# A change to a kernel

A Trainium2 kernel in raw Bass. Each change is traced through the code before it is run; then its result is given, and at the end why.

## The inputs

From the reference program:

~~~python
kernel_name = 'mk_dlrm_tower_d1_rec_r8_74e773'
~~~

The reference program's inputs, by name, type and shape:

~~~text
dense_ctx: float32 [2048, 16]
ids: int32 [2048, 32]
tbl_0: float32 [125000, 64]
tbl_1: float32 [1000, 64]
tbl_2: float32 [1250, 64]
tbl_3: float32 [1000, 64]
tbl_4: float32 [12500, 64]
tbl_5: float32 [12500, 64]
tbl_6: float32 [12500, 64]
tbl_7: float32 [125000, 64]
tbl_8: float32 [12500, 64]
tbl_9: float32 [12500, 64]
tbl_10: float32 [12500, 64]
tbl_11: float32 [1000, 64]
tbl_12: float32 [1250, 64]
tbl_13: float32 [1250, 64]
tbl_14: float32 [12500, 64]
tbl_15: float32 [1250, 64]
tbl_16: float32 [1250, 64]
tbl_17: float32 [1000, 64]
tbl_18: float32 [1250, 64]
tbl_19: float32 [1000, 64]
tbl_20: float32 [1250, 64]
tbl_21: float32 [1000, 64]
tbl_22: float32 [1000, 64]
tbl_23: float32 [12500, 64]
tbl_24: float32 [1000, 64]
tbl_25: float32 [12500, 64]
tbl_26: float32 [1250, 64]
tbl_27: float32 [1000, 64]
tbl_28: float32 [1000, 64]
tbl_29: float32 [1250, 64]
tbl_30: float32 [1250, 64]
tbl_31: float32 [1000, 64]
W_top1: float32 [512, 512]
b_top1: float32 [512]
W_top2: float32 [512, 256]
b_top2: float32 [256]
W_top3: float32 [256, 1]
L0_rec_kernel: float32 [64, 496, 64]
~~~

## The kernel

This version passes the check below.

~~~python
from contextlib import ExitStack
import numpy as np
import concourse.bass as bass
from concourse import mybir
BATCH = 2048
FIELDS = 32
EMBED = 64
DENSE = 16
HID1 = 512
HID2 = 256
P = 128
PARTS = [512, 768, 768]
WIDE = max(PARTS)
BANK = 512
SLOT = 2 * BANK
SLOTS = 3
STEPS = FIELDS - 1
PAIRS = FIELDS // 2
STAGES = 4
PAIR_SLOTS = PAIRS + 1
FEEDS = 3
AHEAD = 1
PRODUCT_COLS = 8 * WIDE
PREP_AHEAD = 4
MLP_FROM, MLP_PER_STEP, TURN_AT, SPLIT_AT = 2, 2, 1, 3
GROUP = 4
K_COLS = FIELDS * EMBED
PREP = 1024
F32 = mybir.dt.float32
F32R = mybir.dt.float32r
I32 = mybir.dt.int32
ALU = mybir.AluOpType
ACTF = mybir.ActivationFunctionType
PART_AT = [sum(PARTS[:n]) for n in range(len(PARTS))]
CHUNKS = [-(-w // BANK) for w in PARTS]
CHUNK = [w // c for w, c in zip(PARTS, CHUNKS)]
BLOCKS = [w // P for w in PARTS]
PER_BANK = [BANK // w for w in CHUNK]
BUNDLE = [2 * b // c for b, c in zip(PER_BANK, CHUNKS)]
RING = [PRODUCT_COLS // w // GROUP * GROUP for w in PARTS]
assert sum(PARTS) == BATCH and max(CHUNKS) <= 2
def tiles_of(j):
    return (j + 1) // 2
def tiles_until(j):
    return sum(tiles_of(s) for s in range(1, j + 1))
TILES = tiles_until(STEPS)
SUM_ROWS = TILES * 2
KTILES = SUM_ROWS // P
KTILE = TILES // KTILES
GROUPS = TILES // GROUP
PREPS = TILES * P // (2 * PREP)
assert SUM_ROWS == HID1 and SUM_ROWS % P == 0
def tile_number(n, j, p):
    return n * TILES + tiles_until(j - 1) + p
def pair_number(n, p):
    return n * PAIRS + p
def sums_until(n, g, c):
    return GROUPS * sum(CHUNKS[:n]) + g * CHUNKS[n] + c + 1
def pair_index(i, j):
    return i * (FIELDS - 1) - i * (i - 1) // 2 + (j - i - 1)
def sum_row(t):
    return t // KTILE, 32 * (t % GROUP) + 2 * (t % KTILE // GROUP)
def rows_of_top1():
    rows, spare = np.zeros(SUM_ROWS, np.int64), []
    for j in range(1, FIELDS):
        for p in range(tiles_of(j)):
            q, at = sum_row(tile_number(0, j, p))
            for s in range(2):
                if 2 * p + s < j:
                    rows[P * q + at + s] = pair_index(2 * p + s, j)
                else:
                    rows[P * q + at + s] = FIELDS * (FIELDS - 1) // 2 + len(spare)
                    spare.append(P * q + at + s)
    assert len(spare) == DENSE
    return rows, spare
def k_at(j):
    return P * tiles_until(j - 1)
def k_cols(j):
    return P * tiles_of(j)
def bundles_of(n, j):
    bundles, p = [], 0
    while p < tiles_of(j):
        size = 1
        while (size < BUNDLE[n] and p + size < tiles_of(j)
               and (tiles_until(j - 1) + p + size) % RING[n]
               and pair_number(n, p + size) % PAIR_SLOTS):
            size += 1
        bundles.append((p, size))
        p += size
    return bundles
def make_plan():
    steps = [(n, j) for n in range(len(PARTS)) for j in range(1, FIELDS)]
    def pair_for(s):
        if s < len(steps):
            n, j = steps[s]
            if j == 1 or j % 2 == 0:
                return n, j // 2
    plan, preps = [], [("prep", m) for m in range(PREPS)]
    plan += preps[:2]
    preps = preps[2:]
    for s in range(AHEAD + 1):
        if pair_for(s):
            plan += [("turn", *pair_for(s)), ("split", *pair_for(s))]
        if s < AHEAD:
            plan.append(("feed", *steps[s]))
    plan += [("load", *steps[s]) for s in range(FEEDS - 1)]
    waiting = []
    for n in range(len(PARTS)):
        sums = [(g, c) for g in range(GROUPS) for c in range(CHUNKS[n])]
        def sum_next():
            g, c = sums.pop(0)
            plan.append(("sum", n, g, c))
            if (g + 1) * GROUP % KTILE == 0:
                q = (g + 1) * GROUP // KTILE - 1
                plan.append(("z", n, q, c))
                if c == CHUNKS[n] - 1:
                    plan.append(("dense", n, q))
        starts = []
        for j in range(1, FIELDS):
            s = n * STEPS + j - 1
            if s + FEEDS - 1 < len(steps):
                plan.append(("load", *steps[s + FEEDS - 1]))
            if s + AHEAD < len(steps):
                plan.append(("feed", *steps[s + AHEAD]))
            while preps and k_at(min(j + PREP_AHEAD + 1, FIELDS)) > preps[0][1] * 2 * PREP:
                plan.append(preps.pop(0))
            if j >= MLP_FROM:
                for _ in range(MLP_PER_STEP):
                    if waiting:
                        plan.append(waiting.pop(0))
            bundles = bundles_of(n, j)
            last = len(bundles) - 1
            turned = pair_for(s + AHEAD + 1)
            for k, (p, size) in enumerate(bundles):
                starts.append(tiles_until(j - 1) + p)
                plan.append(("tile", n, j, p, size))
                while sums and len(starts) >= 4 and GROUP * (sums[0][0] + 1) <= starts[-2 - 2 * sums[0][1]]:
                    sum_next()
                if turned and k == min(TURN_AT, last):
                    plan.append(("turn", *turned))
                if turned and k == min(SPLIT_AT, last):
                    plan.append(("split", *turned))
        while sums:
            sum_next()
        for c in range(CHUNKS[n]):
            waiting += [("mlp", n, c, 1, m) for m in range(HID1 // P)]
            waiting += [("mlp", n, c, 2, m) for m in range(HID2 // P)]
            waiting += [("mlp", n, c, 3, 0), ("y", n, c)]
    return plan + waiting
PLAN = make_plan()
UNITS = [x[1:] for x in PLAN if x[0] == "mlp"]
SLOTTED = [x for x in PLAN if x[0] in ("tile", "turn", "mlp")]
SLOT_OF = {x: k for k, x in enumerate(SLOTTED)}
RESULTS = [x[1:] for x in PLAN if x[0] == "y"]
KEPT = [x[1:] for x in PLAN if x[0] == "z"]
def sum_bank(n, q, c):
    return c if CHUNKS[n] == 2 else q % 2
def tower_kernel(nc, dense_t, ids, tables, k_rec, w1, b1, w2, b2, w3, out):
    spare_in = [[(d, row) for d, row in enumerate(rows_of_top1()[1]) if row // P == q] for q in range(KTILES)]
    ctx = ExitStack()
    with ctx:
        def sb(name, shape, dt=F32):
            return ctx.enter_context(nc.sbuf_tensor(name, shape, dt))
        def sem(name):
            return ctx.enter_context(nc.semaphore(name))
        k_store = nc.dram_tensor("k_store", [P, TILES * P], F32, kind="Internal").ap()
        pair_emb = sb("pair_emb", [P, PAIR_SLOTS, WIDE])
        pair_hi = sb("pair_hi", [P, 2, WIDE], F32R)
        pair_lo = sb("pair_lo", [P, 2, WIDE], F32R)
        emb_hi = sb("emb_hi", [P, FEEDS, WIDE], F32R)
        emb_lo = sb("emb_lo", [P, FEEDS, WIDE], F32R)
        k_split = sb("k_split", [P, FEEDS, K_COLS], F32R)
        product = sb("product", [P, PRODUCT_COLS])
        stage = sb("stage", [P, STAGES, max(BLOCKS), 2, EMBED])
        zt = sb("zt", [P, KTILES, WIDE])
        h1 = sb("h1", [P, HID1 // P, max(CHUNK)])
        h2 = sb("h2", [P, HID2 // P, max(CHUNK)])
        w1_sb = sb("w1_sb", [P, KTILES, HID1])
        w2_sb = sb("w2_sb", [P, HID1 // P, HID2])
        w3_sb = sb("w3_sb", [P, HID2 // P])
        b1_sb = sb("b1_sb", [P, HID1 // P])
        b2_sb = sb("b2_sb", [P, HID2 // P])
        ids_sb = sb("ids_sb", [P, BATCH // P, FIELDS], I32)
        ident = sb("ident", [P, P])
        ones_sel = sb("ones_sel", [P, 62])
        y_sb = sb("y_sb", [1, 2, max(CHUNK)])
        free = WIDE - PARTS[0]
        prep_slots = -(-PREP // free)
        prep_cols = PREP // prep_slots
        assert 4 * prep_slots <= PAIRS and prep_cols * prep_slots == PREP and 2 * PREP <= KTILES * HID1
        def prep_raw(m):
            at = m % 2 * PREP
            return w1_sb[:, :, :].rearrange("p q n -> p (q n)")[:, at:at + PREP].rearrange("p (x n) -> p x n", n=prep_cols)
        def prep_part(part, m):
            at = (2 * part + m % 2) * prep_slots
            return pair_emb[:, at:at + prep_slots, PARTS[0]:PARTS[0] + prep_cols]
        products_ps = ctx.enter_context(nc.psum_tensor("products_ps", [P, SLOTS * SLOT], F32))
        sums_ps = ctx.enter_context(nc.psum_tensor("sums_ps", [P, 2, BANK], F32))
        def slot_ps(x):
            k, n = SLOT_OF[x] % SLOTS, x[1]
            pitch = CHUNK[n] if PER_BANK[n] > 1 else BANK
            return products_ps[:, k * SLOT:(k + 1) * SLOT].rearrange("p (x n) -> p x n", n=pitch)[:, :, 0:CHUNK[n]]
        def turned_at(n, p):
            at = SLOT_OF["turn", n, p] % SLOTS * SLOT
            return products_ps[:, at:at + PARTS[n]]
        ids_in = sem("ids_in")
        weights_in = sem("weights_in")
        consts = sem("consts")
        ident_cleared = sem("ident_cleared")
        sel_cleared = sem("sel_cleared")
        gathered = [sem(f"gathered{s}") for s in range(STAGES)]
        pair_turned = sem("pair_turned")
        pair_ready = sem("pair_ready")
        hi_ready = sem("hi_ready")
        lo_ready = sem("lo_ready")
        emb_fed = [sem(f"emb_fed{s}") for s in range(FEEDS)]
        own_fed = sem("own_fed")
        k_raw_in = [sem(f"k_raw_in{s}") for s in range(2)]
        k_hi_ready = sem("k_hi_ready")
        k_lo_ready = sem("k_lo_ready")
        k_stored = [sem(f"k_stored{s}") for s in range(2)]
        k_loaded = [sem(f"k_loaded{s}") for s in range(FEEDS)]
        tile_made = sem("tile_made")
        multiplied = sem("multiplied")
        summed = sem("summed")
        z_copied = sem("z_copied")
        dense_placed = [sem(f"dense_placed{q}") for q in range(KTILES)]
        unit_made = sem("unit_made")
        unit_kept = sem("unit_kept")
        y_out = [sem(f"y_out{s}") for s in range(2)]
        def gathers_until(n, p):
            r = pair_number(n, p)
            return sum(2 * BLOCKS[x // PAIRS] for x in range(r % STAGES, r + 1, STAGES))
        def step_number(n, j):
            return n * STEPS + j - 1
        def tiles_before_step(s):
            n, j = s // STEPS, s % STEPS + 1
            return n * TILES + tiles_until(j)
        def wait_pair_fed(engine, r):
            n, p = r // PAIRS, r % PAIRS
            for j in (2 * p, 2 * p + 1):
                if j >= 1:
                    s = step_number(n, j)
                    engine.wait_ge(emb_fed[s % FEEDS], 16 * 2 * (s // FEEDS + 1))
        def wait_stored(engine, m):
            for k in (m - 1, m):
                if k >= 0:
                    engine.wait_ge(k_stored[k % 2], 16 * 4 * (k // 2 + 1))
        block = ctx.enter_context(nc.Block())
        @block.sync
        def _(sp):
            def load_k_raw(m):
                if m >= 2:
                    sp.wait_ge(k_lo_ready, m - 1)
                sp.dma_start(prep_raw(m), k_rec[m].rearrange("p (x n) -> p x n", n=prep_cols)).then_inc(k_raw_in[m % 2], 16)
            sp.dma_start(ids_sb[:, :, :], ids).then_inc(ids_in, 16)
            load_k_raw(0)
            load_k_raw(1)
            sp.dma_start(w2_sb[:, :, :], w2.rearrange("(q p) n -> p q n", p=P)).then_inc(weights_in, 16)
            with nc.allow_non_contiguous_dma(reason="a few hundred values"):
                sp.dma_start(w3_sb[:, :], w3.rearrange("(q p) o -> p (q o)", p=P)).then_inc(weights_in, 16)
                sp.dma_start(b1_sb[:, :], b1.rearrange("(q p) -> p q", p=P)).then_inc(weights_in, 16)
                sp.dma_start(b2_sb[:, :], b2.rearrange("(q p) -> p q", p=P)).then_inc(weights_in, 16)
            for what, *x in PLAN:
                if what == "load":
                    n, j = x
                    s = step_number(n, j)
                    if s >= FEEDS:
                        sp.wait_ge(tile_made, tiles_before_step(s - FEEDS))
                    if n == 0:
                        wait_stored(sp, (k_at(j) + k_cols(j) - 1) // (2 * PREP))
                    sp.dma_start(k_split[:, s % FEEDS, 0:k_cols(j)].bitcast(F32),
                                 k_store[:, k_at(j):k_at(j) + k_cols(j)]).then_inc(k_loaded[s % FEEDS], 16)
                elif what == "feed":
                    n, j = x
                    s, w = step_number(n, j), PARTS[n]
                    if s >= FEEDS:
                        sp.wait_ge(tile_made, tiles_before_step(s - FEEDS))
                    r = pair_number(n, j // 2)
                    sp.wait_ge(lo_ready, r + 1)
                    own = slice(EMBED * (j % 2), EMBED * (j % 2) + EMBED)
                    other = slice(EMBED - own.start, EMBED - own.start + EMBED)
                    for part, to in ((pair_hi, emb_hi), (pair_lo, emb_lo)):
                        sp.dma_start(to[other, s % FEEDS, 0:w].bitcast(F32),
                                     part[own, r % 2, 0:w].bitcast(F32)).then_inc(emb_fed[s % FEEDS], 16)
                elif what == "y":
                    n, c = x
                    k, at, w = RESULTS.index((n, c)), PART_AT[n] + c * CHUNK[n], CHUNK[n]
                    sp.wait_ge(unit_kept, UNITS.index((n, c, 3, 0)) + 1)
                    sp.dma_start(out[:, at:at + w], y_sb[:, k % 2, 0:w]).then_inc(y_out[k % 2], 16)
                elif what == "prep":
                    m, = x
                    sp.wait_ge(k_lo_ready, m + 1)
                    for part in range(2):
                        for half in range(2):
                            cols = slice((2 * m + half) * PREP, (2 * m + half + 1) * PREP)
                            sp.dma_start(k_store[EMBED * part:EMBED * (part + 1), cols].rearrange("p (x n) -> p x n", n=prep_cols),
                                         prep_part(part, m)[EMBED * half:EMBED * (half + 1)]).then_inc(k_stored[m % 2], 16)
                    if m + 2 < PREPS:
                        load_k_raw(m + 2)
                    if m == PREPS - 1:
                        sp.dma_start(w1_sb[:, :, :], w1.rearrange("(q p) n -> p q n", p=P)).then_inc(weights_in, 16)
                elif what == "dense":
                    n, q = x
                    sp.wait_ge(z_copied, KEPT.index((n, q, CHUNKS[n] - 1)) + 1)
                    for d, row in spare_in[q]:
                        sp.dma_start(zt[row % P:row % P + 1, row // P, 0:PARTS[n]],
                                     dense_t[d:d + 1, PART_AT[n]:PART_AT[n] + PARTS[n]]).then_inc(dense_placed[q], 16)
            for k in range(2):
                sp.wait_ge(y_out[k], 16 * len(RESULTS[k::2]))
        @block.gpsimd
        def _(pool):
            nc.gpsimd.memset(ident[:, :], 0.0).then_inc(ident_cleared, 1)
            pool.wait_ge(ident_cleared, 1)
            nc.gpsimd.affine_select(out=ident[:, :], in_=ident[:, :], compare_op=ALU.not_equal, fill=1.0,
                                    base=0, pattern=[[-1, P]], channel_multiplier=1).then_inc(consts, 1)
            pool.wait_ge(ids_in, 16)
            for n in range(len(PARTS)):
                for p in range(PAIRS):
                    r = pair_number(n, p)
                    if r >= STAGES:
                        pool.wait_ge(pair_turned, r - STAGES + 1)
                    for f in range(2):
                        for t in range(BLOCKS[n]):
                            nc.gpsimd.indirect_dma_start(
                                stage[:, r % STAGES, t, f, :], None, tables[2 * p + f],
                                bass.IndirectOffsetOnAxis(
                                    ap=ids_sb[:, PART_AT[n] // P + t, 2 * p + f:2 * p + f + 1], axis=0),
                            ).then_inc(gathered[r % STAGES], 16)
        @block.scalar
        def _(act):
            for what, *x in PLAN:
                if what == "prep":
                    m, = x
                    act.wait_ge(k_raw_in[m % 2], 16 * (m // 2 + 1))
                    if m >= 2:
                        act.wait_ge(k_stored[m % 2], 16 * 4 * (m // 2))
                    nc.scalar.activation(prep_part(0, m).bitcast(F32R), prep_raw(m), ACTF.Copy).then_inc(k_hi_ready, 1)
                elif what == "turn":
                    n, p = x
                    r, w = pair_number(n, p), PARTS[n]
                    act.wait_ge(pair_turned, r + 1)
                    if n == 1:
                        wait_stored(act, PREPS - 1)
                    if r >= PAIR_SLOTS:
                        before = r - PAIR_SLOTS
                        act.wait_ge(multiplied, tile_number(before // PAIRS, STEPS, before % PAIRS) + 1)
                    nc.scalar.activation(pair_emb[:, r % PAIR_SLOTS, 0:w], turned_at(n, p), ACTF.Copy).then_inc(pair_ready, 1)
                    if r >= 2:
                        wait_pair_fed(act, r - 2)
                    nc.scalar.activation(pair_hi[:, r % 2, 0:w], turned_at(n, p), ACTF.Copy).then_inc(hi_ready, 1)
                elif what == "feed":
                    n, j = x
                    s, w, r = step_number(n, j), PARTS[n], pair_number(n, j // 2)
                    act.wait_ge(lo_ready, r + 1)
                    if s >= FEEDS:
                        act.wait_ge(tile_made, tiles_before_step(s - FEEDS))
                    own = slice(EMBED * (j % 2), EMBED * (j % 2) + EMBED)
                    nc.scalar.activation(emb_hi[own, s % FEEDS, 0:w], pair_hi[own, r % 2, 0:w].bitcast(F32), ACTF.Copy)
                    nc.scalar.activation(emb_lo[own, s % FEEDS, 0:w], pair_lo[own, r % 2, 0:w].bitcast(F32), ACTF.Copy).then_inc(own_fed, 1)
                elif what == "z":
                    n, q, c = x
                    act.wait_ge(summed, sums_until(n, GROUPS // KTILES * (q + 1) - 1, c))
                    if n >= 1 and q == 0:
                        act.wait_ge(unit_made, UNITS.index((n - 1, CHUNKS[n - 1] - 1, 1, HID1 // P - 1)) + 1)
                    w = CHUNK[n]
                    nc.scalar.activation(zt[:, q, c * w:(c + 1) * w], sums_ps[:, sum_bank(n, q, c), 0:w], ACTF.Copy).then_inc(z_copied, 1)
                elif what == "mlp":
                    n, c, layer, m = x
                    act.wait_ge(unit_made, UNITS.index((n, c, layer, m)) + 1)
                    if n == 0 and c == 0 and layer == 1 and m == 0:
                        act.wait_ge(weights_in, 16 * 5)
                    ps, w = slot_ps((what, *x))[:, 0, :], CHUNK[n]
                    if layer == 1:
                        nc.scalar.activation(h1[:, m, 0:w], ps, ACTF.Relu, bias=b1_sb[:, m:m + 1]).then_inc(unit_kept, 1)
                    elif layer == 2:
                        nc.scalar.activation(h2[:, m, 0:w], ps, ACTF.Relu, bias=b2_sb[:, m:m + 1]).then_inc(unit_kept, 1)
                    else:
                        k = RESULTS.index((n, c))
                        if k >= 2:
                            act.wait_ge(y_out[k % 2], 16 * (k // 2))
                        nc.scalar.activation(y_sb[:, k % 2, 0:w], ps[0:1, :], ACTF.Copy).then_inc(unit_kept, 1)
        @block.vector
        def _(dve):
            nc.vector.memset(ones_sel[:, :], 0.0).then_inc(sel_cleared, 1)
            dve.wait_ge(sel_cleared, 1)
            nc.vector.memset(ones_sel[0:EMBED, 30:31], 1.0).then_inc(consts, 1)
            nc.vector.memset(ones_sel[EMBED:P, 31:32], 1.0).then_inc(consts, 1)
            for what, *x in PLAN:
                if what == "prep":
                    m, = x
                    dve.wait_ge(k_hi_ready, m + 1)
                    nc.vector.tensor_tensor(prep_part(1, m).bitcast(F32R), prep_raw(m), prep_part(0, m),
                                            ALU.subtract).then_inc(k_lo_ready, 1)
                elif what == "split":
                    n, p = x
                    r, w = pair_number(n, p), PARTS[n]
                    dve.wait_ge(hi_ready, r + 1)
                    nc.vector.tensor_tensor(pair_lo[:, r % 2, 0:w], pair_emb[:, r % PAIR_SLOTS, 0:w], pair_hi[:, r % 2, 0:w].bitcast(F32),
                                            ALU.subtract).then_inc(lo_ready, 1)
                elif what == "tile":
                    n, j, p, size = x
                    t, w = tiles_until(j - 1) + p, PARTS[n]
                    if p == 0:
                        dve.wait_ge(pair_ready, pair_number(n, tiles_of(j) - 1) + 1)
                    dve.wait_ge(tile_made, n * TILES + t + size)
                    if t + size > RING[n]:
                        dve.wait_ge(summed, sums_until(n, (t + size - 1 - RING[n]) // GROUP, CHUNKS[n] - 1))
                    elif n >= 1:
                        dve.wait_ge(summed, sums_until(n - 1, GROUPS - 1, CHUNKS[n - 1] - 1))
                    at = pair_number(n, p) % PAIR_SLOTS
                    if CHUNKS[n] == 1:
                        pairs = pair_emb[:, at:at + size, 0:w]
                    else:
                        pairs = pair_emb[:, at, 0:w].rearrange("p (x n) -> p x n", n=CHUNK[n])
                    kept = product[:, t % RING[n] * w:(t % RING[n] + size) * w].rearrange("p (x n) -> p x n", n=CHUNK[n])
                    nc.vector.tensor_tensor(kept, slot_ps((what, *x))[:, 0:size * CHUNKS[n], :], pairs,
                                            ALU.mult).then_inc(multiplied, size)
        @block.tensor
        def _(pe):
            pe.wait_ge(consts, 3)
            def claim_slot(x):
                k = SLOT_OF[x]
                if k >= SLOTS:
                    before = SLOTTED[k - SLOTS]
                    if before[0] == "tile":
                        _, n, j, p, size = before
                        pe.wait_ge(multiplied, tile_number(n, j, p) + size)
                    elif before[0] == "turn":
                        pe.wait_ge(hi_ready, pair_number(*before[1:]) + 1)
                    else:
                        pe.wait_ge(unit_kept, UNITS.index(before[1:]) + 1)
            for what, *x in PLAN:
                if what == "turn":
                    n, p = x
                    r = pair_number(n, p)
                    pe.wait_ge(gathered[r % STAGES], 16 * gathers_until(n, p))
                    claim_slot((what, *x))
                    for t in range(BLOCKS[n]):
                        rows = stage[:, r % STAGES, t, :, :].rearrange("p f e -> p (f e)")
                        last = nc.tensor.transpose(turned_at(n, p)[:, t * P:(t + 1) * P], rows, ident[:, :])
                    last.then_inc(pair_turned, 1)
                elif what == "tile":
                    n, j, p, size = x
                    s, w = step_number(n, j), CHUNK[n]
                    if p == 0:
                        pe.wait_ge(emb_fed[s % FEEDS], 16 * 2 * (s // FEEDS + 1))
                        pe.wait_ge(own_fed, s + 1)
                        pe.wait_ge(k_loaded[s % FEEDS], 16 * (s // FEEDS + 1))
                    claim_slot((what, *x))
                    ps = slot_ps((what, *x))
                    for k in range(size):
                        weights = k_split[:, s % FEEDS, (p + k) * P:(p + k + 1) * P]
                        for c in range(CHUNKS[n]):
                            cols = slice(c * w, (c + 1) * w)
                            to = ps[:, k * CHUNKS[n] + c, :]
                            nc.tensor.matmul(to, weights, emb_lo[:, s % FEEDS, cols], start=True, stop=False)
                            last = nc.tensor.matmul(to, weights, emb_hi[:, s % FEEDS, cols], start=False, stop=True)
                    last.then_inc(tile_made, size)
                elif what == "sum":
                    n, g, c = x
                    pe.wait_ge(multiplied, n * TILES + GROUP * (g + 1))
                    q, row = sum_row(GROUP * g)
                    bank, w = sum_bank(n, q, c), CHUNK[n]
                    if row == 0:
                        before = [k for k, y in enumerate(KEPT[:KEPT.index((n, q, c))]) if sum_bank(*y) == bank]
                        if before:
                            pe.wait_ge(z_copied, before[-1] + 1)
                    for k in range(GROUP):
                        at = (GROUP * g + k) % RING[n] * PARTS[n] + c * w
                        last = nc.tensor.matmul(sums_ps[32 * k:32 * k + 32, bank, 0:w], ones_sel[:, 30 - row:62 - row],
                                                product[:, at:at + w], start=(row == 0), stop=(row == 30))
                    last.then_inc(summed, 1)
                elif what == "mlp":
                    n, c, layer, m = x
                    u = UNITS.index((n, c, layer, m))
                    if layer == 1 and m == 0:
                        pe.wait_ge(weights_in, 16 * 5)
                    elif m == 0:
                        pe.wait_ge(unit_kept, u)
                    claim_slot((what, *x))
                    ps, w = slot_ps((what, *x))[:, 0, :], CHUNK[n]
                    cols = slice(m * P, (m + 1) * P)
                    if layer == 1:
                        terms = [(w1_sb[:, q, cols], zt[:, q, c * w:(c + 1) * w]) for q in range(KTILES)]
                    elif layer == 2:
                        terms = [(w2_sb[:, q, cols], h1[:, q, 0:w]) for q in range(HID1 // P)]
                    else:
                        terms = [(w3_sb[:, q:q + 1], h2[:, q, 0:w]) for q in range(HID2 // P)]
                    to = ps[0:1, :] if layer == 3 else ps
                    for k, (weights, moving) in enumerate(terms):
                        if layer == 1 and m == 0:
                            pe.wait_ge(z_copied, KEPT.index((n, k, c)) + 1)
                            pe.wait_ge(dense_placed[k], 16 * len(spare_in[k]) * (n + 1))
                        last = nc.tensor.matmul(to, weights, moving, start=(k == 0), stop=(k == len(terms) - 1))
                    last.then_inc(unit_made, 1)
def kernel(**inputs):
    import concourse.bacc as bacc
    from concourse.bass_utils import run_bass_kernel_spmd
    rows, _ = rows_of_top1()
    k = np.asarray(inputs["L0_rec_kernel"])
    k_rec = np.zeros((EMBED, SUM_ROWS, EMBED), k.dtype)
    for j in range(1, FIELDS):
        at = k_at(j) // EMBED
        k_rec[:, at:at + j] = k[:, [pair_index(i, j) for i in range(j)]]
    k_rec = k_rec.reshape(EMBED, PREPS, 2, PREP).transpose(1, 2, 0, 3).reshape(PREPS, P, PREP)
    laid_out = {
        "dense_t": np.ascontiguousarray(np.asarray(inputs["dense_ctx"]).T),
        "ids": np.ascontiguousarray(np.asarray(inputs["ids"]).reshape(BATCH // P, P, FIELDS).transpose(1, 0, 2)),
        "k_rec": k_rec,
        "w1": np.ascontiguousarray(np.asarray(inputs["W_top1"])[rows]),
        "b1": inputs["b_top1"], "w2": inputs["W_top2"], "b2": inputs["b_top2"], "w3": inputs["W_top3"],
        **{f"tbl_{f}": inputs[f"tbl_{f}"] for f in range(FIELDS)},
    }
    nc = bacc.Bacc("TRN2", target_bir_lowering=False, num_devices=1)
    arrays, aps = {}, {}
    for name, a in laid_out.items():
        a = np.ascontiguousarray(a)
        arrays[f"in_{name}"] = a
        aps[name] = nc.dram_tensor(f"in_{name}", a.shape, mybir.dt.from_np(a.dtype), kind="ExternalInput").ap()
    out = nc.dram_tensor("out_y", [BATCH, 1], F32, kind="ExternalOutput").ap()
    tower_kernel(nc, aps["dense_t"], aps["ids"], [aps[f"tbl_{f}"] for f in range(FIELDS)], aps["k_rec"],
                 aps["w1"], aps["b1"], aps["w2"], aps["b2"], aps["w3"], out.rearrange("b o -> o b"))
    return run_bass_kernel_spmd(nc, [arrays], core_ids=[0]).results[0]["out_y"]
~~~

## The check

Each version is built for the chip and then run in the instruction-level simulator with its race detector on. The run must end, and the outputs must be finite and agree with the reference within bounds. A version can fail by a data race, a semaphore race, a deadlock, NaN or inf, wrong values, a read of memory that it has not written, or a refusal by the build. The simulator fills memory that was never written with NaN and refuses most reads of bytes that still belong to an earlier tile.

## Change 1, to the kernel above

~~~diff
--- before.py
+++ after.py
@@ -19,7 +19,7 @@
 STAGES = 4
 PAIR_SLOTS = PAIRS + 1
 FEEDS = 3
-AHEAD = 1
+AHEAD = 2
 PRODUCT_COLS = 8 * WIDE
 PREP_AHEAD = 4
 MLP_FROM, MLP_PER_STEP, TURN_AT, SPLIT_AT = 2, 2, 1, 3
~~~

### Trace

1. The diff has one hunk: `AHEAD` goes from 1 to 2. It is read only in `make_plan`. It moves "feed" entries to `steps[s + 2]` and "turn"/"split" to `pair_for(s + 3)`. Touched through the plan: `emb_hi`/`emb_lo` (3 slots), `pair_hi`/`pair_lo` (2 slots), `pair_emb` (17 slots), the PSUM slot order, and every wait placed by plan order. No shape changes.

2. Start of the plan. `for s in range(AHEAD + 1)` now gives turn/split (0,0), feed (0,1), turn/split (0,1), feed (0,2); `pair_for(2)` is None because j=3. Then loads of steps 0 and 1. At j=1 come load (0,3), feed (0,3), and later turn (0,2). Feed (0,3) needs `lo_ready` 2, and split (0,1) precedes it on the vector queue. The start closes.

3. Could a feed two steps ahead overwrite a slot of `emb_hi` still in use? At step s the feed is for s+2 and waits `tile_made, tiles_before_step(s + 2 - FEEDS)`, which covers step s-1. Slots are (s+2)%3 = (s-1)%3. Example: feed of step 10 uses slot 1 and waits for step 7, the last reader of slot 1. The three slots hold s, s+1 and s+2. Both the sync DMAs and the scalar copies have this wait, so it closes.

4. Could `pair_hi[r % 2]` be overwritten before pair r-2 is fed? Turn r is emitted in step j=2r-3 within a part, and feeds up to j+2=2r-1 have already been listed. Pair r-2 needs feeds 2r-4 and 2r-3, both earlier in the plan. `wait_pair_fed(act, r - 2)` waits for their DMAs; the scalar engine's own copies are counted by `own_fed`, which the tensor engine waits for before it transposes pair r, and turn r waits for `pair_turned`. `pair_lo` follows through `hi_ready`. This closes for middle trips, for example r=8 at j=13.

5. Boundary between parts, with real numbers. Step 31 is (1,1), step 32 is (1,2). `pair_for(31)` is (1,0), r=16, emitted at s=28 (j=29). `pair_for(32)` is (1,1), r=17, emitted at s=29 (j=30).
 For r=16, `r >= PAIR_SLOTS` is 16 >= 17, false, so no old reader is waited for. Its `wait_stored(act, PREPS - 1)` needs prep 15, which is listed by j=27, since `k_at(32)` = 32768 exceeds 15*2048 = 30720. That closes.

6. For r=17 the slot of `pair_emb` is 17 % 17 = 0, still holding pair (0,0). The scalar engine runs `act.wait_ge(multiplied, tile_number(before // PAIRS, STEPS, before % PAIRS) + 1)` with before=0: `tile_number(0, 31, 0) + 1`. `tiles_until(30)` = 2*(1+...+15) = 240, so the wait is for `multiplied` >= 241. Tile 240 belongs to j=31. Is that tile reachable before the wait must be met?

7. The vector queue at j=30. `tiles_until(29)` is 225, `tiles_of(30)` is 15, `RING[0]` is 12, `BUNDLE[0]` is 2. Bundles start (0,2), (2,1) because 228 is a multiple of 12, (3,2), (5,2). Turn r=17 follows k=1, and split r=17 follows k=3. When the vector engine reaches that split, `multiplied` can be at most 225+7 = 232. The split runs `dve.wait_ge(hi_ready, r + 1)`, that is 18.

8. The cycle: `hi_ready` reaches 18 only by the scalar engine's second copy of turn 17, which stands behind its wait for `multiplied` 241. `multiplied` is incremented only by vector "tile" instructions, and tiles 232 to 240 stand after the blocked split on the same queue. Each engine is blocked in its own program order by the other. No DMA or pool increment touches either semaphore. The Trainium skill describes the VectorE and ScalarE queues as strict FIFO, so nothing behind the waits can overtake them.

9. Was this closed by the old distance? With 1, `pair_for(s + 2)` placed turn 17 at s=30 (j=31), after the bundle of p=0, whose multiplication raises the count to at least 241 before the split. The new placement is one step earlier, which removes exactly that property.

10. Other places. The tensor engine may write turn 17 into its PSUM slot, but `claim_slot` then stops the third later slotted entry at `hi_ready` 18; this joins the stall. Sync feed of step 32, listed at j=31, waits `lo_ready` 18 and also stops. `y_out` is never complete, so the run cannot end.

11. Weighing: earlier steps show no race or uninitialised read; feed slots and pair slots remain guarded by waits. The certain fault on every schedule is the scalar/vector cycle late in part 0, at j=30, before any output is written. The forecast is a deadlock.

Verdict before the run: it deadlocks (chance of passing: 2 in 100).

### Result

The version deadlocked.

~~~text
DeadlockException: Deadlock detected!
simulate(): machine quiescent with 42 timeline(s) still parked — deadlock:
  core 0 I-1475: parked on SemWait { wait: SyncWait { sync_type: semaphore, id: 109, ant_name: Some("pair_turned"), wait_mode: sem_ge_imm, wait_value: Some(19), wait_reg: None }, receive_overhead_ns: 8 }
  core 0 I-2700: parked on SemWait { wait: SyncWait { sync_type: semaphore, id: 127, ant_name: Some("multiplied"), wait_mode: sem_ge_imm, wait_value: Some(241), wait_reg: None }, receive_overhead_ns: 8 }
  core 0 I-3733: parked on SemWait { wait: SyncWait { sync_type: semaphore, id: 111, ant_name: Some("hi_ready"), wait_mode: sem_ge_imm, wait_value: Some(18), wait_reg: None }, receive_overhead_ns: 7 }
  core 0 I-426: parked on SemWait { wait: SyncWait { sync_type: semaphore, id: 126, ant_name: Some("tile_made"), wait_mode: sem_ge_imm, wait_value: Some(240), wait_reg: None }, receive_overhead_ns: 0 }
  core 0 I-6507: parked on SemWait { wait: SyncWait { sync_type: semaphore, id: 111, ant_name: Some("hi_ready"), wait_mode: sem_ge_imm, wait_value: Some(18), wait_reg: None }, receive_overhead_ns: 29 }
[cut]
~~~

## Trying a fix

Steps 6 to 8 found it: the message's `multiplied` 241 is turn 17's wait to reuse slot 0, and `hi_ready` 18 includes the vector split's wait. `PAIR_SLOTS` must also cover the pair turned a step earlier. Pair 33 reusing pair 16's slot repeats the slip at (1,30).

~~~diff
--- before.py
+++ after.py
@@ -18,5 +18,5 @@
 PAIRS = FIELDS // 2
 STAGES = 4
-PAIR_SLOTS = PAIRS + 1
+PAIR_SLOTS = PAIRS + 2
 FEEDS = 3
 AHEAD = 2
~~~

With 18 slots, turn 17 has no former owner. Turn 18 comes at (1,1), after tile 240; turn 33 reuses pair 15 of part 0, and turn 34 comes at (2,1). The extra slot costs 3072 bytes per partition, taking the total to about 191300, below 208 KiB. Prep still uses slots 0 to 15. Uncounted `emb_fed` increments follow the counted ones through `tile_made`. A hidden semaphore or ordering fault is the remaining risk. Chance of passing: 91 in 100.

The patched version passed the check.

The pass confirms that one more `pair_emb` slot ends the stall with `AHEAD = 2` kept, and that no second fault stood behind it in the check; the patched version was not run on a chip. The patch cures the fault and gives up only 3072 bytes per partition. Turns 17 and 33 are both mended by the single edit. The try's total of about 191300 bytes is right: the printed shapes with 18 slots add up to 191256 bytes per partition, which is below 208 KiB.

## Why change 1 failed

The rule comes from the code: on in-order queues, a wait must not need an increment queued behind an instruction that this wait blocks. Before the change, the first bundle of step (0,31) stood ahead of the turn and its split, so the count the turn waited for was reached first. A chip would hang as well, by the same program order (not run).

The trace in hindsight. The forecast was right for the real cause, and steps 6 to 8 decided it. Step 10 is false where it says that the sync feed of step 32 "waits `lo_ready` 18 and also stops". Sync stops earlier: load of step 32 precedes that feed in the plan and waits for `tile_made` 240 (`tiles_before_step(29)`), the wait of I-426; the feed itself would also test `tile_made` first. The message's `pair_turned` 19 is the gather of r=22, which confirms that turn 17 was done on the tensor engine.

To carry over. When a lookahead constant moves entries earlier in one shared plan, recompute for each reused ring slot, within a part and across parts, whether the release count it waits for is still reachable from instructions ahead of the next blocked one on every in-order queue.
